# A change to a kernel

A Trainium2 kernel in raw Bass. Each change is traced through the code before it is run; then its result is given, and at the end why.

## The inputs

From the reference program:

~~~python
kernel_name = 'mk_gnn_preln_d2_gnn_r16_206b36'
~~~

The reference program's inputs, by name, type and shape:

~~~text
x: float32 [6250, 128]
src: int32 [200000]
dst: int32 [200000]
edge_attr_16: float32 [200000, 16]
L0_gnn_W1l: float32 [256, 128]
L0_gnn_W1r: float32 [256, 128]
L0_gnn_b1: float32 [256]
L0_gnn_W2l: float32 [128, 256]
L0_gnn_W2r: float32 [128, 256]
L0_gnn_b2: float32 [128]
L0_gnn_gamma: float32 [128]
L0_gnn_beta: float32 [128]
L1_gnn_W: float32 [128, 128]
L1_gnn_W_edge: float32 [16, 128]
L1_gnn_att_src: float32 [4, 32]
L1_gnn_att_dst: float32 [4, 32]
L1_gnn_att_edge: float32 [4, 32]
L1_gnn_bias: float32 [128]
~~~

## The kernel

This version passes the check below. Parts that the changes do not touch are left out, as marked.

~~~python
import itertools
from contextlib import ExitStack
import concourse.bass as bass
import numpy as np
from concourse import mybir
from concourse.alu_op_type import AluOpType as ALU
F32 = mybir.dt.float32
I32 = mybir.dt.int32
BF16 = mybir.dt.bfloat16
I16 = mybir.dt.int16
ACT = mybir.ActivationFunctionType
AX = mybir.AxisListType
DVE_ONLY = (mybir.EngineType.DVE,)
P = 128
N_NODES, D = 6250, 128
N_EDGES, D_EDGE = 200000, 16
D_HID = 256
HEADS, C_HEAD = 4, 32
N_BLK = -(-N_NODES // P)
QUAD = 4
NB = -(-N_BLK // QUAD) * QUAD
TAIL = N_NODES - (N_BLK - 1) * P
J = 15
TRI = 3
NT = J // TRI
MAX_CHUNKS = (N_EDGES + N_BLK * (P - 1)) // P
N_GRP = 2 * -(-MAX_CHUNKS // (2 * J))
KC = -(-N_GRP * J // P)
NK = KC * P
# ... lines 30 to 33 left out
XW = HEADS * HW
MW = XW + 2 * HEADS
# ... lines 36 to 41 left out
NOV = -(-(N_EDGES // P) // P)
NSL = N_BLK + NOV
assert NSL % 2 == 0 and N_BLK % 7 == 0
NG = N_BLK // 7
# ... lines 46 to 61 left out
    def link(self, ins, alone=False):
        self.mark(ins)
        if alone:
            hold(self.eng, self.semaphore, self.count())
        else:
            self.join()
# ... lines 68 to 79 left out
def build(nc, x, src, dst, edge_attr, W1l, W1r, b1, W2l, W2r, b2, gamma, beta,
          W, W_edge, att_src, att_dst, att_edge, bias, out):
    with ExitStack() as top:
        stages = []
        used, stale, kinds = [], [], {}
        def sb(name, shape, dt=F32, at=top):
            return at.enter_context(nc.sbuf_tensor(f"{name}_{len(stages)}", shape, dt))
        def ps(name, shape, at):
            return at.enter_context(nc.psum_tensor(f"{name}_{len(stages)}", shape, F32))
        def sem(name, at, gathers=False):
            for n in itertools.count():
                h = at.enter_context(nc.semaphore(f"{name}_{len(stages)}" + n * "_"))
                assert h.num not in stale
                if kinds.setdefault(h.num, gathers) == gathers:
                    used.append(h.num)
                    return h
# ... lines 96 to 102 left out
        x_keep = nc.dram_tensor("x_keep", [P, NB, D], F32).ap()
        x_tab = nc.dram_tensor("x_tab", [NB * P, XW], F32).ap()
# ... lines 105 to 115 left out
        OHB = sb("OHB", [P, NK], BF16)
        ek4i = sb("ek4i", [P, KC], I32)
        ident = sb("ident", [P, P])
        rowi = sb("rowi", [P, P])
# ... lines 120 to 127 left out
        gam = sb("gam", [P, D])
        bet = sb("bet", [P, D])
        bia = sb("bia", [P, D])
        eps = sb("eps", [P, 1])
        first = sb("first", [P, KC])
# ... lines 133 to 135 left out
        ACC = sb("ACC", [P, NB, MW])
        AE = sb("AE", [P, HEADS, NK])
        XS = ExitStack()
        H = sb("H", [P, NB, XW], F32, XS)
        SPL = sb("SPL", [P, NB, 3, D], BF16, XS)
# ... lines 141 to 148 left out
        X = SPL[:].rearrange("p b s f -> p (b s f)")[:, 0:2 * NB * D].bitcast(F32).rearrange("p (b f) -> p b f", b=NB)
        def stage(body):
            stages.append(body.__name__)
            with ExitStack() as at, nc.Block() as block:
                if stale:
                    @block.sync
                    def _(sp):
                        low = 0
                        while low < len(stale):
                            high = low
                            while high + 1 < len(stale) and stale[high + 1] == stale[high] + 1:
                                high += 1
                            sp.sem_clear(range(stale[low], stale[high] + 1))
                            low = high + 1
# ... lines 163 to 165 left out
        def prepare(at, block):
# ... lines 167 to 174 left out
            s_d = sem("p_d", at)
            s_p = sem("p_p", at)
# ... lines 177 to 179 left out
            s_b = sem("p_b", at)
            s_e = sem("p_e", at)
            s_x = sem("p_x", at)
# ... lines 183 to 187 left out
            s_h = sem("p_h", at)
            NTURN = -(-KC // 4)
            full = N_BLK - 1
# ... lines 191 to 254 left out
            def _(sp):
                sp.dma_start(dst_pad[0:N_EDGES].rearrange("(a b) -> a b", a=400),
                             dst.rearrange("(a b) -> a b", a=400)).then_inc(s_in, 16)
                sp.dma_start(src_pad[0:N_EDGES].rearrange("(a b) -> a b", a=400),
                             src.rearrange("(a b) -> a b", a=400)).then_inc(s_in, 16)
                sp.wait_ge(s_pad, 2)
                sp.dma_start(dst_pad[N_EDGES:].rearrange("(a b) -> a b", b=tail_cols),
                             padt[0:tail_rows, 0:tail_cols]).then_inc(s_in, 16)
                sp.dma_start(src_pad[N_EDGES:].rearrange("(a b) -> a b", b=tail_cols),
                             zero[0:tail_rows, 0:tail_cols]).then_inc(s_in, 16)
                sp.wait_ge(s_in, 64)
                sp.dma_start(rows[:], dst_pad.rearrange("(c p e) -> p c e", p=P, e=P)).then_inc(s_rows, 16)
                sp.dma_start(X[:, 0:full // 2, :], xb[:, 0:full // 2, :]).then_inc(s_x, 16)
                sp.wait_ge(s_z, 1)
                sp.dma_start(X[0:TAIL, full, :], x[full * P:, :]).then_inc(s_x, 16)
                sp.wait_ge(s_d, 14)
                sp.dma_start(KL, KEY[P - 1:P, :]).then_inc(s_kl, 16)
                sp.dma_start(ae_tab[N_EDGES * HEADS:].rearrange("(a b) -> a b", a=16),
                             zero[0:16, :].bitcast(F32)).then_inc(s_at, 16)
                sp.wait_ge(s_at, 16)
            @block.scalar
            def _(act):
# ... lines 277 to 303 left out
            def _(pool):
                pool.memset(padt[:], SENTINEL).then_inc(s_pad, 1)
                pool.memset(zero[:], 0).then_inc(s_pad, 1)
                pool.iota(irow[:], pattern=[[1, P]], base=0, channel_multiplier=0).then_inc(s_io, 1)
                pool.iota(icol[:], pattern=[[0, 1]], base=0, channel_multiplier=1).then_inc(s_io, 1)
                pool.iota(kio, pattern=[[1, NK]], base=0, channel_multiplier=0,
                          allow_small_or_imprecise_dtypes=True).then_inc(s_io, 1)
                pool.iota(kpc[:], pattern=[[P * P, KC]], base=0, channel_multiplier=P,
                          allow_small_or_imprecise_dtypes=True).then_inc(s_io, 1)
                pool.wait_ge(s_d, 4)
                pool.indirect_dma_start(
                    brow[0:N_BLK + 1, :], None, dst_pad.rearrange("(r e) -> r e", e=P),
                    bass.IndirectOffsetOnAxis(ap=t1i[0:N_BLK + 1, :], axis=0)).then_inc(s_g1, 16)
                pool.wait_ge(s_d, 9)
                flat_s = src_pad.rearrange("(o e) -> o e", o=1)
                flat_d = dst_pad.rearrange("(o e) -> o e", o=1)
                for c in range(KC):
                    pool.indirect_dma_start(srows[:, c, :], None, flat_s, bass.IndirectOffsetOnAxis(
                        ap=eki[:, c:c + 1], axis=1)).then_inc(s_gs, 16)
                pool.wait_ge(s_d, 10)
                for c in range(KC):
                    pool.indirect_dma_start(rows[:, c, :], None, flat_d, bass.IndirectOffsetOnAxis(
                        ap=eki[:, c:c + 1], axis=1)).then_inc(s_gd, 16)
                for c in range(KC):
                    pool.indirect_dma_start(nrows[:, c, :], None, flat_d, bass.IndirectOffsetOnAxis(
                        ap=ek1i[:, c:c + 1], axis=1)).then_inc(s_gn, 16)
            @block.vector
            def _(dve):
                own = sem("p_own", at)
                n = [0]
                def link(ins):
                    n[0] += 1
                    ins.then_inc(own, 1)
                    dve.wait_ge(own, n[0])
                steps = [0]
# ... lines 339 to 451 left out
            def _(pe):
# ... lines 453 to 490 left out
        def starts(at, block):
            s_io = sem("l_io", at)
            s_c = sem("l_c", at)
            s_pc = sem("l_pc", at)
            s_t1 = sem("l_t1", at)
            s_b = [sem(f"l_b{k}", at, gathers=True) for k in range(NG)]
# ... lines 497 to 550 left out
            def _(sp):
                for t in range(E_STEPS):
                    if t >= 3:
                        sp.wait_ge(s_ea, t - 2)
                    sp.dma_start(at_in[0:EP, t % 3, :], attr[:, t * ES * D_EDGE:(t + 1) * ES * D_EDGE]
                                 ).then_inc(s_at[t % 3], 16)
                    if t == 8:
                        sp.wait_ge(s_io, 3)
                        sp.dma_start(s_tab[0:NOV * P].rearrange("(t p) q -> t (p q)", p=P), zr[0:NOV, :]
                                     ).then_inc(s_zt, 16)
                        sp.dma_start(r_tab[NOV * P:], zr[:, 0:D]).then_inc(s_zt, 16)
                sp.wait_ge(s_zt, 32)
            @block.gpsimd
            def _(pool):
                pool.iota(dthr, pattern=[[1, NV]], base=0, channel_multiplier=0).then_inc(s_io, 1)
                pool.iota(dcol[:], pattern=[[P, N_BLK]], base=0, channel_multiplier=1,
                          allow_small_or_imprecise_dtypes=True).then_inc(s_io, 1)
                pool.memset(zr, 0.0).then_inc(s_io, 1)
                rows = dst_pad.rearrange("(r e) -> r e", e=P)
                for k in range(NG):
                    pool.wait_ge(s_t1, k + 1)
                    if k >= 3:
                        pool.wait_ge(s_bc, k - 2)
                    for b in range(7):
                        pool.indirect_dma_start(BROW[:, k % 3, b, :], None, rows, bass.IndirectOffsetOnAxis(
                            ap=t1i[:, 7 * k + b:7 * k + b + 1], axis=0)).then_inc(s_b[k], 16)
            @block.scalar
            def _(act):
# ... lines 579 to 605 left out
            def _(pe):
# ... lines 607 to 649 left out
            def _(dve):
# ... lines 651 to 739 left out
        def count_sums(at, block):
# ... lines 741 to 790 left out
            A = [flat_tile(0), flat_tile(1)]
            W8 = N_BLK * 8
            EARLY = 20
            order = list(range(EARLY)) + list(range(N_BLK, NSL)) + list(range(EARLY, N_BLK))
# ... lines 795 to 802 stand in the diff
                    sp.wait_ge(s_ev, UNITS * (i + 1))
                    sp.dma_start(a_tab[t].rearrange("p (h s) -> p h s", h=N_BLK), A[i % 2]).then_inc(s_sv[i % 2], 16)
                    o = i - OV0 - 3
                    if 0 <= o < NOV:
                        sp.wait_ge(s_rp, o + 1)
                        sp.dma_start(r_tab[o * P:(o + 1) * P], RP[:, o % 2]).then_inc(s_rt, 16)
                        sp.wait_ge(s_rt, 16 * (o + 1))
                for u in range(2):
                    sp.wait_ge(s_sv[u], 8 * NSL)
            @block.gpsimd
            def _(pool):
# ... lines 814 to 818 left out
                def rows_behind(k):
                    if k == 0:
                        pool.wait_ge(s_rt, 16 * NOV)
                    if k >= 2:
                        pool.wait_ge(s_oa, k - 1)
                    for b in range(QUAD * k, min(QUAD * k + QUAD, N_BLK)):
                        pool.indirect_dma_start(OVG[:, k % 2, b % QUAD, :], None, r_tab, bass.IndirectOffsetOnAxis(
                            ap=OVG_I[:, b:b + 1], axis=0)).then_inc(s_ov[k % 2], 16)
                done = 0
                for i, t in enumerate(order):
# ... lines 829 to 832 left out
                    pool.indirect_dma_start(srows[:, i % 4, :], None, flat_s, bass.IndirectOffsetOnAxis(
                        ap=EKI[:, t:t + 1], axis=1)).then_inc(s_g[i % 4], 16)
                    if i >= 3 and done < N_BLK:
                        for b in range(done, min(done + 13, N_BLK)):
                            pool.indirect_dma_start(s_tab, bass.IndirectOffsetOnAxis(ap=OVI[:, b:b + 1], axis=0),
                                                    VAL[:, b, :], None).then_inc(s_sc, 16)
                        done += 13
                        if done >= N_BLK:
                            pool.wait_ge(s_sc, 16 * N_BLK)
# ... lines 842 to 849 stand in the diff
                    act.wait_ge(s_tt, i + 1)
                    if i >= 2:
                        act.wait_ge(s_oh, UNITS * (i - 1))
                    act.copy(LH[:, i % 2], psT[:, 0:2 * P]).then_inc(s_lh, 1)
                turned(0)
                for i in range(NSL):
                    for u in range(UNITS):
                        n = UNITS * i + u
                        act.wait_ge(s_bm, n + 1)
                        if u == 0 and i >= 2:
                            act.wait_ge(s_pr, i - 1)
                            act.wait_ge(s_sv[i % 2], 16 * (i // 2))
                        act.copy(A[i % 2][:, :, UN_S * u:UN_S * (u + 1)].rearrange("p h (k s) -> p k h s", k=2),
                                 psA[:, n % 2, :, 0:W8].rearrange("p k (h s) -> p k h s", s=8)).then_inc(s_ev, 1)
                        if u == 2 and i + 1 < NSL:
                            turned(i + 1)
            @block.tensor
            def _(pe):
# ... lines 868 to 893 left out
                def combine(o):
                    pe.wait_ge(s_rs, OV0 + o + 1)
# ... lines 896 to 932 left out
            def _(dve):
# ... lines 934 to 1044 left out
        def hidden(at, block):
# ... lines 1046 to 1050 left out
            s_s = sem("d_s", at)
            s_t = sem("d_t", at)
            s_e = sem("d_e", at)
            s_p = sem("d_p", at)
            s_h = sem("d_h", at)
            s_o = sem("d_o", at)
            s_y = sem("d_y", at)
            s_b = sem("d_b", at)
# ... lines 1059 to 1066 left out
            pt = ps("pt", [P, 2, 512], at)
# ... lines 1068 to 1070 left out
            def _(sp):
                sp.dma_start(b2all[:], b2.rearrange("(o f) -> o f", o=1).to_broadcast([P, D])).then_inc(s_r, 16)
            @block.gpsimd
            def _(pool):
                pool.wait_ge(s_r, 16)
                with pool.Fori(0, NP2) as t:
                    hold(pool, s_s, t + 1)
                    pair = bass.ds(t * PAIR, PAIR)
                    pool.tensor_tensor(H[:, pair, 0:D], H[:, pair, 0:D],
                                       b2all[:, None, :].to_broadcast([P, PAIR, D]), ALU.add).then_inc(s_b, 1)
            @block.scalar
            def _(act):
                def stage_h(t, u):
                    act.copy(H2[:, u], H[:, bass.ds(t * PAIR, PAIR), 0:D]).then_inc(s_s, 1)
                def step(t, u, ahead=True, following=True):
# ... lines 1086 to 1094 left out
                    for m in range(2):
                        last = act.activation(HID[:, u, m], ph[:, u, m * 256:(m + 1) * 256], ACT.Relu,
                                              bias=b1c[:, m:m + 1])
# ... lines 1098 to 1108 left out
            def _(pe):
                def turn(t, u, fresh=False):
                    pe.wait_ge(s_a, t + 1)
                    pe.wait_ge(s_s, t + 1)
                    if not fresh:
                        pe.wait_ge(s_e, t - 1)
# ... lines 1115 to 1117 left out
                    mm.then_inc(s_t, 1)
                def first(t, u):
                    pe.wait_ge(s_e, t + 1)
                    pe.wait_ge(s_h, t)
# ... lines 1122 to 1125 left out
                    mm.then_inc(s_p, 1)
                def second(t, u):
                    pe.wait_ge(s_h, t + 2)
# ... lines 1129 to 1134 left out
                pe.sem_inc(s_p, 1)
                pe.sem_inc(s_h, 1)
                pe.sem_inc(s_o, 2)
# ... lines 1138 to 1150 left out
            def _(dve):
                def mean(t, u):
                    dve.tensor_tensor(A2[:, u], ACC[:, bass.ds(t * PAIR, PAIR), 0:D],
                                      RCNT[:, bass.ds(t * PAIR, PAIR)][:, :, None].to_broadcast([P, PAIR, D]),
                                      ALU.mult).then_inc(s_a, 1)
                def finish(t, u):
# ... lines 1157 to 1161 left out
                    dve.wait_ge(s_b, t + 1)
# ... lines 1163 to 1169 left out
                dve.sem_inc(s_y, 2)
                mean(0, 0)
                mean(1, 1)
                dve.wait_ge(s_t, 1)
                mean(2, 0)
                def step(t, u):
                    dve.wait_ge(s_t, t + 2)
# ... lines 1177 to 1187 left out
        def product_and_norm(at, block):
            NQ = NB // QUAD
# ... lines 1190 to 1194 left out
            s_cm = sem("q_cm", at)
            s_rp = sem("q_rp", at)
            s_rt = sem("q_rt", at)
# ... lines 1198 to 1203 stand in the diff
            s_v = sem("q_v", at)
            s_a = sem("q_a", at)
            s_r = sem("q_r", at)
            s_z = sem("q_z", at)
            s_f = sem("q_f", at)
            s_h = sem("q_h", at)
            s_t = sem("q_t", at)
            s_e = sem("q_e", at)
            s_p = sem("q_p", at)
            s_x = sem("q_x", at)
# ... lines 1214 to 1219 left out
            A = [flat_tile(0), flat_tile(1), A2[:]]
# ... lines 1221 to 1224 left out
            X = sb("X", [P, 3, QUAD, D], F32, at)
# ... lines 1226 to 1231 left out
            U = sb("U", [P, QUAD, D], F32, at)
            V = sb("V", [P, QUAD, D], F32, at)
            HT = sb("HT", [P, QUAD * P], F32, at)
# ... lines 1235 to 1238 left out
            pt = ps("pt", [P, 512], at)
            pw = ps("pw", [P, 2, 512], at)
            pe_a = ps("pe_a", [P, 512], at)
            full = N_BLK - 1
            xb = x[0:full * P].rearrange("(b p) f -> p b f", p=P)
# ... lines 1244 to 1253 stand in the diff
                    if i >= 3:
                        sp.wait_ge(s_pr, i - 2)
                    sp.dma_start(A[i % 3], a_tab[t].rearrange("p (h s) -> p h s", h=N_BLK)).then_inc(s_ld[i % 3], 16)
                    o = i - 5
                    if 0 <= o < NOV:
                        sp.wait_ge(s_rp, o + 1)
                        sp.dma_start(r_tab[o * P:(o + 1) * P], RP[:, o % 2]).then_inc(s_rt, 16)
                        sp.wait_ge(s_rt, 16 * (o + 1))
            @block.gpsimd
            def _(pool):
                def beta(q):
                    n = 1 if q < NQ - 1 else 1
                    pool.wait_ge(s_xl[q % 3], 16 * (q // 3 + n))
                    pool.tensor_tensor(X[:, q % 3], X[:, q % 3], bet[:, None, :].to_broadcast([P, QUAD, D]), ALU.add
                                       ).then_inc(s_b, 1)
                flat = ae_tab.rearrange("(o e) -> o e", o=1)
                def edge_terms(n):
                    if n >= 2:
# ... lines 1272 to 1277 stand in the diff
                pool.wait_ge(s_rt, 16 * NOV)
                for q in range(NQ):
                    if q >= 2:
                        pool.wait_ge(s_oa, q - 1)
                    for b in range(QUAD * q, min(QUAD * q + QUAD, N_BLK)):
                        pool.indirect_dma_start(OVG[:, q % 2, b % QUAD, :], None, r_tab, bass.IndirectOffsetOnAxis(
# ... lines 1284 to 1291 stand in the diff
                    if q >= 3:
                        act.wait_ge(s_xk[q % 3], 16 * (q // 3))
                    if q < NQ - 1:
                        act.dma_start(X[:, q % 3], xb[:, QUAD * q:QUAD * q + QUAD, :]).then_inc(s_xl[q % 3], 16)
                    else:
                        act.dma_start(X[0:TAIL, q % 3, 0], x[full * P:, :]).then_inc(s_xl[q % 3], 16)
                def sqrt(n):
                    act.wait_ge(s_v, n + 1)
                    act.activation(sd[:], nv[:], ACT.Sqrt, bias=eps[:], scale=1.0 / D).then_inc(s_a, 1)
# ... lines 1301 to 1317 stand in the diff
                    act.dma_start(tab[:, QUAD * q:QUAD * q + QUAD, :], H[:, QUAD * q:QUAD * q + QUAD, :]
                                  ).then_inc(s_xt, 16)
                def turned(n):
# ... lines 1321 to 1329 left out
                for i in range(NSL):
                    for q in range(NQ - 1):
                        if i == ends[q] + 1:
# ... lines 1333 to 1345 stand in the diff
                    act.wait_ge(s_xk[k], 16 * ((NQ - k + 2) // 3))
                for k in range(2):
                    act.wait_ge(s_as[k], 16 * ((KC - k + 1) // 2))
            @block.tensor
            def _(pe):
# ... lines 1351 to 1356 left out
                        mm = pe.matmul(psC[:, 0:D], SAME[:, o % 2, 1], RP[:, (o - 1) % 2], start=False, stop=True)
                    mm.then_inc(s_cm, 1)
                def turn(q):
# ... lines 1360 to 1373 stand in the diff
                def turn_edges(n):
                    pe.wait_ge(s_ag[n % 2], 16 * (n // 2 + 1))
                    if n >= 1:
# ... lines 1377 to 1381 left out
                for i in range(NSL):
# ... lines 1383 to 1403 left out
            def _(dve):
                c = Chain(dve, own)
                def rows(i):
# ... lines 1407 to 1409 left out
                    else:
# ... lines 1411 to 1413 left out
                        if o >= 1:
                            dve.tensor_scalar(SAME[:, o % 2, 1], DFREE[:, o], DCOL[:, o - 1:o], lastp[:],
                                              ALU.is_equal, ALU.mult)
                    dve.wait_ge(s_pr, i + 1)
                    dve.tensor_reduce(to, psR[:, i % 2, 0:3 * D].rearrange("p (s f) -> p f s", s=3),
                                      AX.X, ALU.add).then_inc(s_rs, 1)
                def whole(o):
                    dve.wait_ge(s_cm, o + 1)
                    if o >= 2:
# ... lines 1423 to 1454 stand in the diff
                    for n in range(2):
                        dve.tensor_copy(H[:, QUAD * q + 2 * n:QUAD * q + 2 * n + 2, :], o[:, n, :, 0:XW])
                    for n in range(2):
                        last = dve.tensor_copy(ADST[:, QUAD * q + 2 * n:QUAD * q + 2 * n + 2, :], o[:, n, :, XW:])
                    last.then_inc(s_x, 1)
                    dve.wait_ge(s_x, q + 1)
                    quad = slice(QUAD * q, QUAD * q + QUAD)
                    dve.tensor_tensor(SELF[:, quad], H[:, quad].rearrange("p b (h c) -> p b h c", h=HEADS)[:, :, :, C_HEAD],
                                      ADST[:, quad], ALU.add)
                for i in range(NSL):
                    if 1 < i <= NOV + 1:
                        whole(i - 2)
                    for q in range(NQ):
# ... lines 1468 to 1482 left out
        def attention(at, block):
# ... lines 1484 to 1490 left out
            s_c = sem("a_c", at)
            s_kb = sem("a_kb", at)
            s_kc = sem("a_kc", at)
            s_mk = sem("a_mk", at)
            s_tr = sem("a_tr", at)
            s_te = sem("a_te", at)
            s_x = sem("a_x", at)
            s_l = sem("a_l", at)
# ... lines 1499 to 1506 left out
            s_f = sem("a_f", at)
            s_fm = sem("a_fm", at)
            s_fx = sem("a_fx", at)
            s_dl = sem("a_dl", at)
            s_p = sem("a_p", at)
            s_ms = sem("a_ms", at)
# ... lines 1513 to 1518 stand in the diff
            s_ae = sem("a_ae", at)
            AD = sb("AD", [P, HEADS, NK], F32, at)
            ADT = sb("ADT", [NB, HEADS, P], F32, at)
# ... lines 1522 to 1524 left out
            G = sb("G", [P, 3, J, XW], F32, at)
            OH = sb("OH", [P, 4, J, P], F32, at)
            OHT = sb("OHT", [P, J, P], F32, at)
            MSG = sb("MSG", [P, 2, J, MW], F32, at)
# ... lines 1529 to 1547 left out
            pt = ps("pt", [P, 2, 512], at)
# ... lines 1549 to 1554 left out
            rowq = pq[:, 0:P]
# ... lines 1556 to 1558 left out
            OHF = OHT[:].rearrange("p j f -> p (j f)")[0:NB, 0:NK]
            px_l = px[:, 0:R].rearrange("p (h j) -> p h j", h=HEADS)
            pm = pc[:, 192:192 + R].rearrange("p (h j) -> p h j", h=HEADS)
            pf = px[:, 256:256 + HEADS]
# ... lines 1563 to 1566 left out
            def steps(eng, body):
                with eng.Fori(0, N_GRP // UN) as i:
                    for u in range(UN):
                        body(i, u, UN * i + u)
            @block.sync
            def _(sp):
                sp.dma_start(AE[:], ae_t).then_inc(s_ael, 16)
            @block.gpsimd
            def _(pool):
                def step(i, u, g):
                    pool.wait_ge(s_i, g + 1)
                    hold(pool, s_ms, g + 1)
                    for j in range(J):
                        pool.indirect_dma_start(
                            G[:, u % 3, j, :], None, x_tab, bass.IndirectOffsetOnAxis(
                                ap=idx[:, u % 3, j:j + 1], axis=0)).then_inc(s_g[u % 3], 16)
                steps(pool, step)
            @block.scalar
            def _(act):
# ... lines 1586 to 1588 left out
                def turned(g):
                    act.wait_ge(s_x, g + 1)
                    act.copy(ADG[:].rearrange("p j h -> p h j"), AD[:, :, bass.ds(g * J, J)])
                    for n in range(NF):
                        w = min(4, J - 4 * n)
                        act.wait_ge(s_tr, g * NF + n + 1)
                        if n == NF - 1:
                            act.wait_ge(s_mk, g + 1)
                            act.copy(KT[:], pk).then_inc(s_kc, 1)
                        act.copy(OHT[:, 4 * n:4 * n + w, :].rearrange("p a b -> p (a b)"), pt[:, n % 2, 0:w * P]
                                 ).then_inc(s_te, 1)
# ... lines 1600 to 1602 left out
                act.copy(ADT[:].rearrange("b h p -> b (h p)"), pt[0:NB, 0, :]).then_inc(s_ac, 1)
# ... lines 1604 to 1625 left out
            def _(pe):
# ... lines 1627 to 1637 left out
                def spread(g, chunks):
                    if chunks[0] == 0:
                        pe.wait_ge(s_l, g + 1)
                    for j in chunks:
                        if j % 4 == 0:
                            pe.wait_ge(s_te, g * NF + j // 4 + 3)
                        mm = pe.matmul(px_l[:, :, j], OHT[:, j, :], ADG[:, j, :], start=True, stop=True)
                    if chunks[-1] == J - 1:
                        mm.then_inc(s_x, 1)
                def sums(g, u, banks):
                    for t in banks:
                        pe.wait_ge(s_c, (g + 2) * J + (t + 1) * TRI)
# ... lines 1650 to 1654 left out
                pe.sem_inc(s_x, 1)
# ... lines 1656 to 1658 left out
                pe.wait_ge(s_one, 1)
# ... lines 1660 to 1669 left out
                def step(i, u, g):
# ... lines 1671 to 1679 left out
                    pe.wait_ge(s_mp, g + 1)
                    pe.wait_ge(s_ms, g + 3)
# ... lines 1682 to 1692 left out
                    pe.matmul(pf, OH[0:1, u % 4, 0, :], f1[:], start=True, stop=True).then_inc(s_fx, 1)
# ... lines 1694 to 1697 left out
                pe.wait_ge(s_ms, N_GRP + 3)
                pe.wait_ge(s_mp, N_GRP + 1)
                sums(N_GRP - 1, UN - 1, range(NT))
            @block.vector
            def _(dve):
                def one_hot(g, u):
                    dve.tensor_tensor(OH[:, u % 4], rowq[:, None, :].to_broadcast([P, J, P]),
                                      REL[:, bass.ds(g * J, J)][:, :, None].to_broadcast([P, J, P]),
                                      ALU.is_equal).then_inc(s_o, 1)
                def messages(g, u):
                    dve.wait_ge(s_p, g + 2)
                    dve.tensor_tensor(MSG[:, u % 2, :, 0:XW].rearrange(x_l, h=HEADS)[:, :, :, 0:C_HEAD],
                                      G[:, u % 3].rearrange(x_l, h=HEADS)[:, :, :, 0:C_HEAD],
                                      jh(PR)[:, :, :, None].to_broadcast([P, J, HEADS, C_HEAD]),
                                      ALU.mult).then_inc(s_ms, 1)
                def masks(g):
# ... lines 1714 to 1716 left out
                    dve.tensor_scalar(LS[:], KT[:], KT[:, P - 1:P], None, ALU.subtract).then_inc(s_mk, 1)
                def blocks(g, at_):
                    _, v = nc.values_load_multi_w_load_instructions(
                        BLK[0:1, bass.ds(g + 2, 1), at_:at_ + 8], engines=DVE_ONLY, min_val=0, max_val=NB - 1)
                    blk[at_:at_ + 8] = v
                def sums(g, u, chunks):
                    for j in chunks:
                        if j % TRI == 0:
                            dve.wait_ge(s_m, (g + 2) * NT + j // TRI + 1)
                        dve.wait_ge(s_c, (g + 2) * J + j + 3 * TRI)
                        a = ACC[:, bass.ds(blk[j], 1), :]
                        k = (NT * (u + 2) + j // TRI) % 3, (j % TRI) * MW
                        dve.tensor_tensor(a, pu[:, k[0], k[1]:k[1] + MW][:, None, :], a, ALU.add).then_inc(s_c, 1)
                def scale(c, g):
                    dve.wait_ge(s_fx, g + 2)
                    dve.wait_ge(s_c, (g + 2) * J + 3 * TRI)
# ... lines 1733 to 1762 stand in the diff
                n_own = 9
                blocks(-2, 0)
                sums(-2, -2, range(8))
                flat = "o h j -> o (h j)"
                x_l = "p j (h c) -> p j h c"
                def step(i, u, g):
# ... lines 1769 to 1771 left out
                    def row(t, at_, n, k=HEADS):
                        return t[:, bass.ds(g * J + at_, n)][:, None, :].to_broadcast([1, k, n])
# ... lines 1774 to 1779 left out
                    dve.wait_ge(s_x, g + 2)
# ... lines 1781 to 1784 left out
                    dve.scalar_tensor_tensor(L[:], L[:], SLOPE, L[:], ALU.mult, ALU.max).then_inc(s_l, 1)
# ... lines 1786 to 1824 left out
                    dve.wait_ge(s_f, g + 1)
# ... lines 1826 to 1828 left out
                    dve.wait_ge(s_mp, g + 1)
# ... lines 1830 to 1839 left out
                blocks(N_GRP - 2, 8)
                sums(N_GRP - 2, UN - 2, range(8, J))
                messages(N_GRP - 1, UN - 1)
                blocks(N_GRP - 1, 0)
                blocks(N_GRP - 1, 8)
# ... lines 1845 to 1848 left out
        def finish(at, block):
            NQ = NB // QUAD
            s_d = sem("f_d", at)
# ... lines 1852 to 1882 stand in the diff
                wide = RCNT[:, :, None].to_broadcast(shape)
                c.link(dve.tensor_tensor(sl[:], ACC[:, :, XW + HEADS:], wide, ALU.mult))
                c.link(dve.tensor_tensor(sl[:], sl[:], SELF[:], ALU.add))
                c.link(dve.scalar_tensor_tensor(sl[:], sl[:], SLOPE, sl[:], ALU.mult, ALU.max))
                c.link(dve.tensor_tensor(mr[:], ACC[:, :, XW:XW + HEADS], NOEDGE[:, :, None].to_broadcast(shape), ALU.add))
# ... lines 1888 to 1890 left out
                dve.wait_ge(s_e, 1)
                c.link(dve.tensor_tensor(mx[:], Ah[:, :, :, C_HEAD], ex[:, 0], ALU.mult))
                c.link(dve.tensor_tensor(mx[:], mx[:], ex[:, 1], ALU.add))
# ... lines 1894 to 1939 stand in the diff
        "L1_gnn_att_dst", "L1_gnn_att_edge", "L1_gnn_bias"]
def kernel(**inputs):
    import concourse.bacc as bacc
# ... lines 1943 to 1953 left out
~~~

## The check

Each version is built for the chip and then run in the instruction-level simulator with its race detector on. The run must end, and the outputs must be finite and agree with the reference within bounds. A version can fail by a data race, a semaphore race, a deadlock, NaN or inf, wrong values, a read of memory that it has not written, or a refusal by the build. The simulator fills memory that was never written with NaN and refuses most reads of bytes that still belong to an earlier tile.

## Change 1, to the kernel above

~~~diff
--- before.py
+++ after.py
@@ -795,8 +795,9 @@
             OV0, T0 = EARLY, 6
             NQ = NB // QUAD
             BEHIND = OV0 + NOV + 8
-            behind_at = [max(BEHIND + k, QUAD * k + QUAD + NOV + 2) for k in range(NQ - 2)]
-            assert T0 + 4 + NOV <= OV0 + 4 and BEHIND - 1 + NQ <= NSL
+            behind_at = [max(BEHIND + k, QUAD * k + QUAD + NOV + 2) for k in range(NQ - 2)] + [NSL, NSL]
+            fetch_at = [t + 3 for t in behind_at]
+            assert T0 + 4 + NOV <= OV0 + 4 and all(behind_at[k] > behind_at[k - 1] for k in range(1, NQ - 1))
             @block.sync
             def _(sp):
                 for i, t in enumerate(order):
@@ -842,8 +843,11 @@
                             pool.dma_start(TT, s_tab[0:NOV * P].rearrange("(t p) q -> t (p q)", p=P)
                                            ).then_inc(s_tb, 16)
                     for k in range(NQ):
-                        if i == max(BEHIND - 1 + k, behind_at[k - 2] + 1 if k >= 2 else 0):
+                        if i == fetch_at[k]:
                             rows_behind(k)
+                for k in range(NQ):
+                    if fetch_at[k] >= NSL:
+                        rows_behind(k)
             @block.scalar
             def _(act):
                 def turned(i):
@@ -1198,6 +1202,7 @@
             s_ov = [sem(f"q_ov{k}", at, gathers=True) for k in range(2)]
             s_oa = sem("q_oa", at)
             s_xl = [sem(f"q_xl{k}", at) for k in range(3)]
+            s_bi = sem("q_bi", at)
             s_xk = [sem(f"q_xk{k}", at) for k in range(3)]
             s_xt = sem("q_xt", at)
             s_b = sem("q_b", at)
@@ -1244,10 +1249,12 @@
             tab = x_tab.rearrange("(b p) f -> p b f", p=P)
             order = list(range(N_BLK, NSL)) + list(range(N_BLK))
             ends = [NOV + min(QUAD * q + QUAD, N_BLK) - 1 for q in range(NQ)]
-            turns = [NOV + 6 + 3 * n for n in range(KC)]
+            turns = [max(4 * n + 5, NOV + 4 + n if n >= 2 else 0) for n in range(KC)]
             LAST_I = NSL - 1
+            def width(q):
+                return min(QUAD, N_BLK - QUAD * q)
             def blocks(q):
-                return slice(QUAD * q, min(QUAD * q + QUAD, N_BLK))
+                return slice(QUAD * q, QUAD * q + width(q))
             @block.sync
             def _(sp):
                 for i, t in enumerate(order):
@@ -1272,6 +1279,10 @@
                         pool.wait_ge(s_at, n - 1)
                     pool.indirect_dma_start(aer[:, n % 2, :], None, flat, bass.IndirectOffsetOnAxis(
                         ap=ek4i[:, n:n + 1], axis=1)).then_inc(s_ag[n % 2], 16)
+                def bias(q):
+                    pool.wait_ge(s_h, q + 1)
+                    pool.tensor_tensor(X[:, q % 3], X[:, q % 3], bia[:, None, :].to_broadcast([P, QUAD, D]), ALU.add
+                                       ).then_inc(s_bi, 1)
                 beta(0)
                 edge_terms(0)
                 edge_terms(1)
@@ -1284,8 +1295,12 @@
                             ap=OVG_I[:, b:b + 1], axis=0)).then_inc(s_ov[q % 2], 16)
                     if q >= 1:
                         beta(q)
+                    if q >= 2:
+                        bias(q - 2)
                     if q + 2 < KC:
                         edge_terms(q + 2)
+                bias(NQ - 2)
+                bias(NQ - 1)
             @block.scalar
             def _(act):
                 def load(q):
@@ -1301,17 +1316,19 @@
                     act.wait_ge(s_r, n + 1)
                 def norm(q):
                     sqrt(2 * q)
-                    for b in range(QUAD):
+                    for b in range(width(q)):
                         last = act.activation(U[:, b], ACC[:, QUAD * q + b, 0:D], ACT.Identity, bias=sh[:, 0, b:b + 1],
                                               scale=rs[:, 0, b:b + 1])
                     last.then_inc(s_z, 1)
                     sqrt(2 * q + 1)
                     if q >= 1:
                         act.wait_ge(s_t, q)
-                    for b in range(QUAD):
+                    for b in range(width(q)):
                         last = act.activation(V[:, b], X[:, q % 3, b], ACT.Relu, bias=sh[:, 1, b:b + 1],
                                               scale=rs[:, 1, b:b + 1])
                     last.then_inc(s_h, 1)
+                def keep(q):
+                    act.wait_ge(s_bi, q + 1)
                     act.dma_start(x_keep[:, QUAD * q:QUAD * q + QUAD, :], X[:, q % 3]).then_inc(s_xk[q % 3], 16)
                 def store(q):
                     act.wait_ge(s_x, q + 1)
@@ -1333,13 +1350,17 @@
                             norm(q)
                         if i == ends[q] + 2 and q + 2 < NQ:
                             load(q + 2)
+                        if i == ends[q] + 4:
+                            keep(q)
                         if i == ends[q] + 5:
                             store(q)
                     if i in turns:
                         turned(turns.index(i))
                 norm(NQ - 1)
                 for q in range(NQ):
-                    if ends[q] + 5 >= NSL or q == NQ - 1:
+                    if ends[q] + 4 >= NSL:
+                        keep(q)
+                    if ends[q] + 5 >= NSL:
                         store(q)
                 act.wait_ge(s_xt, 16 * NQ)
                 for k in range(3):
@@ -1360,14 +1381,14 @@
                     pe.wait_ge(s_h, q + 1)
                     if q >= 1:
                         pe.wait_ge(s_e, q)
-                    for b in range(QUAD):
+                    for b in range(width(q)):
                         mm = pe.transpose(pt[:, b * P:b * P + P], V[:, b], ident[:])
                     mm.then_inc(s_t, 1)
                 def weigh(q):
                     pe.wait_ge(s_e, q + 1)
                     if q >= 1:
                         pe.wait_ge(s_x, q)
-                    for b in range(QUAD):
+                    for b in range(width(q)):
                         mm = pe.matmul(pw[:, b // 2, (b % 2) * WA:(b % 2 + 1) * WA], HT[:, b * P:b * P + P],
                                        WX[:], start=True, stop=True)
                     mm.then_inc(s_p, 1)
@@ -1423,32 +1444,33 @@
                         dve.wait_ge(s_rt, 16 * (o - 1))
                     dve.tensor_copy(RP[:, o % 2], psC[:, 0:D]).then_inc(s_rp, 1)
                 def normed(q):
-                    w = min(QUAD, N_BLK - QUAD * q)
+                    w = width(q)
                     dve.wait_ge(s_ov[q % 2], 16 * (QUAD * (q // 2) + w))
                     dve.wait_ge(s_rs, NOV + QUAD * q + w)
                     a = ACC[:, blocks(q), 0:D]
                     dve.tensor_tensor(a, a, OVG[:, q % 2, 0:w], ALU.add).then_inc(s_oa, 1)
                     dve.wait_ge(s_oa, q + 1)
-                    for b in range(QUAD * q, QUAD * q + QUAD):
+                    for b in range(QUAD * q, QUAD * q + w):
                         a = ACC[:, b, 0:D]
                         last = dve.scalar_tensor_tensor(a, a, RCNT[:, b:b + 1], H[:, b, 0:D], ALU.mult, ALU.add)
                     c.link(last)
-                    for b in range(QUAD):
+                    for b in range(w):
                         last = dve.bn_stats(st[:, b], ACC[:, QUAD * q + b, 0:D])
                     c.link(last)
                     scales(dve, c, st, ms[:], nv[:], rs[:, 0], sh[:, 0], sd[:], s_v, s_a, s_r, 2 * q)
                     dve.wait_ge(s_z, q + 1)
-                    c.link(dve.tensor_tensor(U[:], U[:], gam[:, None, :].to_broadcast([P, QUAD, D]), ALU.mult))
+                    c.link(dve.tensor_tensor(U[:, 0:w], U[:, 0:w], gam[:, None, :].to_broadcast([P, w, D]), ALU.mult))
                     dve.wait_ge(s_b, q + 1)
-                    dve.tensor_tensor(X[:, q % 3], X[:, q % 3], U[:], ALU.add).then_inc(s_f, 1)
+                    dve.tensor_tensor(X[:, q % 3, 0:w], X[:, q % 3, 0:w], U[:, 0:w], ALU.add).then_inc(s_f, 1)
                     dve.wait_ge(s_f, q + 1)
-                    for b in range(QUAD):
+                    for b in range(w):
                         last = dve.bn_stats(st[:, b], X[:, q % 3, b])
                     c.link(last)
                     scales(dve, c, st, ms[:], nv[:], rs[:, 1], sh[:, 1], sd[:], s_v, s_a, s_r, 2 * q + 1)
                 def turned(q):
                     dve.wait_ge(s_t, q + 1)
-                    dve.tensor_copy(HT[:], pt[:]).then_inc(s_e, 1)
+                    w = width(q) * P
+                    dve.tensor_copy(HT[:, 0:w], pt[:, 0:w]).then_inc(s_e, 1)
                 def store(q):
                     dve.wait_ge(s_p, q + 1)
                     o = pw[:, :, 0:2 * WA].rearrange("p a (b w) -> p a b w", b=2)
@@ -1513,6 +1535,7 @@
             s_mp = sem("a_mp", at)
             s_one = sem("a_one", at)
             s_ael = sem("a_ael", at)
+            s_zero = sem("a_zero", at)
             s_at = sem("a_at", at)
             s_ac = sem("a_ac", at)
             s_ad = sem("a_ad", at)
@@ -1733,30 +1756,27 @@
                     a = ACC[:, bass.ds(blk[0], 1), 0:XW].rearrange("p a (h c) -> p (a h) c", h=HEADS)
                     c.mark(dve.scalar_tensor_tensor(a, pf[:, :, None].to_broadcast([P, HEADS, HW]), 1.0, a,
                                                     ALU.add, ALU.mult))
-                dve.sem_inc(s_ms, 2)
+                for signal, n in ((s_ms, 2), (s_te, 2), (s_mk, 1), (s_l, 1)):
+                    dve.sem_inc(signal, n)
+                dve.tensor_copy(OHF, OHB[0:NB, :]).then_inc(s_one, 1)
+                dve.tensor_copy(rowq, rowi[:]).then_inc(s_zero, 1)
+                dve.wait_ge(s_zero, 1)
+                one_hot(0, 0)
+                one_hot(1, 1)
                 dve.memset(MS[:], -BIG)
                 dve.memset(last_m[:], -BIG)
                 dve.memset(aa[:], -BIG)
                 dve.memset(ab[:], -BIG)
                 dve.memset(wb[:], -BIG)
-                dve.memset(OH[:, 2:4], 0.0)
-                dve.memset(MSG[:], 0.0)
-                dve.memset(G[:, 2], 0.0)
                 dve.memset(PR, 0.0)
-                dve.tensor_copy(rowq, rowi[:])
                 dve.memset(pf, 0.0)
-                dve.tensor_copy(OHF, OHB[0:NB, :])
-                dve.memset(ACC[:], 0.0).then_inc(s_one, 1)
-                dve.wait_ge(s_one, 1)
-                dve.sem_inc(s_c, 3 * TRI)
-                dve.sem_inc(s_fx, 1)
-                dve.sem_inc(s_te, 2)
-                dve.sem_inc(s_mk, 1)
-                dve.sem_inc(s_l, 1)
-                dve.sem_inc(s_p, 1)
-                dve.sem_inc(s_mp, 1)
-                one_hot(0, 0)
-                one_hot(1, 1)
+                dve.memset(OH[:, 2:4].bitcast(BF16), 0.0)
+                dve.memset(MSG[:].bitcast(BF16), 0.0)
+                dve.memset(G[:, 2].bitcast(BF16), 0.0)
+                dve.memset(ACC[:].bitcast(BF16), 0.0).then_inc(s_zero, 1)
+                dve.wait_ge(s_zero, 2)
+                for signal, n in ((s_c, 3 * TRI), (s_fx, 1), (s_p, 1), (s_mp, 1)):
+                    dve.sem_inc(signal, n)
                 masks(0)
                 dve.wait_ge(s_ael, 16)
                 blk = [None] * 16
@@ -1852,31 +1872,33 @@
             s_m = sem("f_m", at)
             s_e = sem("f_e", at)
             s_o = sem("f_o", at)
+            s_ab = sem("f_ab", at)
+            s_s = sem("f_s", at)
             s_t = sem("f_t", at)
+            s_x = [sem(f"f_x{k}", at) for k in range(NQ)]
             shape = [P, NB, HEADS]
             sl = sb("sl", shape, F32, at)
             mr = sb("mr", shape, F32, at)
             mx = sb("mx", shape, F32, at)
             de = sb("de", [P, 2, NB, HEADS], F32, at)
             ex = sb("ex", [P, 2, NB, HEADS], F32, at)
-            SIX = 6
-            assert NQ % SIX == 1
-            A = sb("A", [P, SIX, QUAD, D], F32, at)
-            B = sb("B", [P, SIX, QUAD, D], F32, at)
-            s_b = sem("f_b", at)
-            s_ab = sem("f_ab", at)
-            s_s = sem("f_s", at)
+            A = sb("A", [P, 2, QUAD, D], F32, at)
+            B = sb("B", [P, 2, QUAD, D], F32, at)
             X = sb("X", [P, NB, D], F32, at)
             H = sb("H", [P, NB, XW], F32, at)
-            s_x = sem("f_x", at)
-            s_h = sem("f_h", at)
             Hh = H[:].rearrange("p b (h c) -> p b h c", h=HEADS)
             Ah = ACC[:, :, 0:XW].rearrange("p b (h c) -> p b h c", h=HEADS)
+            tab = x_tab.rearrange("(b p) f -> p b f", p=P)
+            def blocks(q):
+                return slice(QUAD * q, min(QUAD * q + QUAD, N_BLK))
             @block.scalar
             def _(act):
-                act.dma_start(H[:], x_tab.rearrange("(b p) f -> p b f", p=P)).then_inc(s_h, 16)
+                for q in range(4):
+                    act.dma_start(H[:, blocks(q), :], tab[:, blocks(q), :]).then_inc(s_x[q], 16)
                 act.wait_ge(s_m, 1)
                 act.activation(ex[:], de[:], ACT.Exp).then_inc(s_e, 1)
+                for q in range(4, NQ):
+                    act.dma_start(H[:, blocks(q), :], tab[:, blocks(q), :]).then_inc(s_x[q], 16)
             @block.vector
             def _(dve):
                 c = Chain(dve, s_o)
@@ -1894,46 +1916,48 @@
                 c.link(dve.reciprocal(mx[:], mx[:]))
                 dve.tensor_tensor(ex[:, 0], ex[:, 0], mx[:], ALU.mult)
                 c.link(dve.tensor_tensor(ex[:, 1], ex[:, 1], mx[:], ALU.mult), alone=True)
-                dve.wait_ge(s_h, 16)
-                def by(n, quad):
-                    return ex[:, n, quad, :][:, :, :, None].to_broadcast([P, QUAD, HEADS, C_HEAD])
+                def by(n, q):
+                    w = blocks(q).stop - blocks(q).start
+                    return ex[:, n, blocks(q), :][:, :, :, None].to_broadcast([P, w, HEADS, C_HEAD])
                 def heads(t):
                     return t.rearrange("p b (h c) -> p b h c", h=HEADS)
-                def steps(first, n):
-                    quad = [bass.ds((first + m) * QUAD, QUAD) for m in range(n)]
-                    for m in range(n):
-                        dve.tensor_tensor(heads(A[:, m]), Ah[:, quad[m], :, 0:C_HEAD], by(0, quad[m]), ALU.mult)
-                        dve.tensor_tensor(heads(B[:, m]), Hh[:, quad[m], :, 0:C_HEAD], by(1, quad[m]), ALU.mult
-                                          ).then_inc(s_ab, 1)
-                    for m in range(n):
-                        dve.wait_ge(s_ab, first + m + 1)
-                        dve.tensor_tensor(A[:, m], A[:, m], B[:, m], ALU.add).then_inc(s_s, 1)
-                    for m in range(n):
-                        dve.wait_ge(s_b, first + m + 1)
-                        dve.wait_ge(s_s, first + m + 1)
-                        dve.tensor_tensor(X[:, quad[m], :], X[:, quad[m], :], A[:, m], ALU.add).then_inc(s_d, 1)
-                    dve.wait_ge(s_d, first + n)
-                with dve.Fori(0, NQ // SIX) as i:
-                    steps(SIX * i, SIX)
-                steps(NQ - 1, 1)
-            @block.gpsimd
-            def _(pool):
-                pool.wait_ge(s_x, 16)
-                with pool.Fori(0, NQ) as i:
-                    x4 = X[:, bass.ds(i * QUAD, QUAD), :]
-                    pool.tensor_tensor(x4, x4, bia[:, None, :].to_broadcast([P, QUAD, D]), ALU.add).then_inc(s_b, 1)
+                def pieces(q):
+                    w = blocks(q).stop - blocks(q).start
+                    return A[:, q % 2, 0:w], B[:, q % 2, 0:w]
+                def weigh(q):
+                    a, b = pieces(q)
+                    dve.tensor_tensor(heads(a), Ah[:, blocks(q), :, 0:C_HEAD], by(0, q), ALU.mult)
+                    dve.wait_ge(s_x[q], 32)
+                    dve.tensor_tensor(heads(b), Hh[:, blocks(q), :, 0:C_HEAD], by(1, q), ALU.mult).then_inc(s_ab, 1)
+                def add(q):
+                    a, b = pieces(q)
+                    dve.wait_ge(s_ab, q + 1)
+                    dve.tensor_tensor(a, a, b, ALU.add).then_inc(s_s, 1)
+                def finish_quad(q):
+                    a, b = pieces(q)
+                    dve.wait_ge(s_s, q + 1)
+                    x = X[:, blocks(q), :]
+                    dve.tensor_tensor(x, x, a, ALU.add).then_inc(s_d, 1)
+                weigh(0)
+                for q in range(NQ):
+                    if q >= 1:
+                        finish_quad(q - 1)
+                    add(q)
+                    if q + 1 < NQ:
+                        weigh(q + 1)
+                finish_quad(NQ - 1)
             @block.sync
             def _(sp):
                 full = N_BLK - 1
                 o = out[0:full * P].rearrange("(b p) f -> p b f", p=P)
-                sp.dma_start(X[:], x_keep).then_inc(s_x, 16)
-                with sp.Fori(0, full // QUAD) as i:
-                    sp.wait_ge(s_d, i + 1)
-                    quad = bass.ds(i * QUAD, QUAD)
-                    sp.dma_start(o[:, quad, :], X[:, quad, :]).then_inc(s_t, 16)
+                for q in range(NQ):
+                    sp.dma_start(X[:, blocks(q), :], x_keep[:, blocks(q), :]).then_inc(s_x[q], 16)
+                for q in range(NQ - 1):
+                    sp.wait_ge(s_d, q + 1)
+                    sp.dma_start(o[:, blocks(q), :], X[:, blocks(q), :]).then_inc(s_t, 16)
                 sp.wait_ge(s_d, NQ)
                 sp.dma_start(out[full * P:, :], X[0:TAIL, full, :]).then_inc(s_t, 16)
-                sp.wait_ge(s_t, 16 * (full // QUAD + 1))
+                sp.wait_ge(s_t, 16 * NQ)
         stage(finish)
 _INS = ["x", "src", "dst", "edge_attr_16", "L0_gnn_W1l", "L0_gnn_W1r", "L0_gnn_b1", "L0_gnn_W2l", "L0_gnn_W2r",
         "L0_gnn_b2", "L0_gnn_gamma", "L0_gnn_beta", "L1_gnn_W", "L1_gnn_W_edge", "L1_gnn_att_src",
~~~

### Trace

1. The hunks in order.
- `count_sums`: `behind_at` gains `[NSL, NSL]`, a new `fetch_at`, a changed assert; pool `rows_behind(k)` moves to `fetch_at[k]`, with a tail loop.
- `product_and_norm`: new `s_bi`, earlier `turns`, `width(q)`; pool `bias(q)` on X; act `norm` narrowed, `keep(q)` split off; PE `turn`/`weigh` and DVE `normed`/`turned` narrowed.
- `attention`: new `s_zero`; DVE preamble reordered, zero memsets on bf16 views, some `sem_inc` earlier.
- `finish`: per-quad semaphores `s_x[q]`, A and B two slots deep, no pool part, unrolled loops.

2. Constants: N_BLK 49, NB 52, NQ 13, TAIL 106, NOV 13, NSL 62, KC 13. With OV0 = 20, BEHIND = 41. `behind_at` is 41..48 for k = 0..7, then 51, 55, 59, 62, 62. The assert over k = 1..11 ends with 62 > 59 and holds; 23 <= 24 holds. `fetch_at` is 44..51, 54, 58, 62, 65, 65, so k = 10, 11, 12 fall to the tail loop and every k is fetched once.

3. Can the later fetch deadlock? Fetch 0 stands behind pool's gather i = 44, into `srows[:, i % 4]`, whose slot was last used by step 40; the consumer at 41 waits for it. Fetch 10 comes after gather 61, whose slot belonged to step 57, before 59. Fetch 12 waits `s_oa >= 11`, met by consumer 10. The exact slot wait is left out, but four slots allow a distance of three. Distinct consumer steps are also what the new assert guards.

4. `turns`: 5, 9, 19, 20, 21, 25, ..., 53. Are the gathers issued by then? `edge_terms(0)` and `(1)` precede the `s_rt` wait on pool. `edge_terms(2)` needs `s_rt` 208, whose last store is sp step 17, and turn 2 is at 19. `edge_terms(4)` is in pool trip 2: `s_oa >= 1`, `beta(2)` from load(2) at act step 18, `bias(0)` from norm(0) at 17, `s_at >= 3` from turn 2 at 19. Turn 4 is at 21. For a middle n, load(n-2) is at 4n+2 and norm(n-4) at 4n-7, both before 4n+5. The order is kept.

5. Does `keep` close a cycle? load(q) waits for the store of q-3. keep(q-3) is at act step 4q+8, load(q) at 4q+10. bias(q-3) is in pool trip q-1, which needs load(q-1) at 4q+6 and an edge turn already done. For q = 12: keep(9) at 56, load(12) at 58. ends[10]+4 = 60 is inside the loop; keep(11) and keep(12) follow `norm(NQ - 1)`, and pool ends with bias(11), bias(12). No cycle.

6. Who orders X around `bias`? Act reads X for the ReLU and increments `s_h` on the last activation; bias waits `s_h >= q+1`. DVE's statistics of X come before through `s_v`. The DMA out waits `s_bi`. The stored value contains the bias once, and `finish` no longer adds it. `bia` is a persistent tensor; its load is left out.

7. Last quad, width 1: V block 0, pt columns 0..127 and one matmul in pw are new. DVE `store` still copies four blocks, so pw blocks 1..3 hold quad 11's products: written, finite, ordered by `s_p`. They reach only blocks 49..51, which hold no node. `scales` likewise finds old `st` entries. X blocks 1..3 for q = 12 are slot 0's quad 9 data, also written. This closes.

8. Attention preamble. PE now passes `s_one` after only the OHF copy, which is the operand it plausibly needs. Pool gathers G slots 0 and 1 on `s_ms` = 2; slot 2 needs 3, which comes from messages(-1) after the memsets. PE `sums(-2)` waits `s_c >= 3`, and `s_c` is raised only after `wait_ge(s_zero, 2)`, covering OH[:, 2:4], MSG and ACC. Rowq has its own `s_zero` wait before `one_hot`. The bf16 views of zero are SBUF only and give the same bytes.

9. Is PSUM bank `px` safe? `pf` is `px[:, 256:260]`, and `spread` writes `px_l` in `px[:, 0:60]`. DVE's `memset(pf, 0.0)` formerly preceded the `s_l` increment; now `s_l` comes first. The Trainium skill says in the PSUM page that engines must be kept apart by bank and quadrant. spread(0) also waits `s_te >= 3`, which needs the one-hot and the act copy but not the memset. What could still order it is PE's `sums(-2)` on `s_c`: DVE consumes `sums(-2, -2, range(8))` before its first step, so PE must issue three of those banks, plausibly in its preamble ahead of spread(0). Lines 1660 to 1679 that decide are left out; the suspicion stays open.

10. `finish`: each `s_x[q]` gets 16 from act and 16 from sp, and DVE waits 32, the full total of both, so no partial count can pass. Act's first four loads precede the Exp wait and the rest follow; DVE's wait on `s_e` depends on none of them. H is read only in loaded blocks, the last being block 48 alone. `x_keep` and X use matching slices. Stores 0..11 plus the tail give 13 increments, equal to 16 * NQ.

11. A slots: trip q issues finish_quad(q-1), which reads A[(q-1) % 2], then add(q), then weigh(q+1), which writes the same slot. The old loop waited on `s_d`; the new one has no such wait. It is a later write after an earlier read on one engine. The Trainium skill states that VectorE is strict FIFO and that the next op starts after the pipe drains; its warning concerns a read after a write. The RAW pairs have waits on `s_ab` and `s_s`. B was read by add(q-1), and finish_quad(q-1) waited `s_s >= q`. This closes on the printed lines.

12. Weighing: loops, counts and shapes agree. The riskiest new access is the `pf` memset beside spread(0), probably closed by the late `s_c` increments through `sums(-2)`. A pass is forecast with real doubt, and a PSUM bank race is the likely alternative.

Verdict before the run: it passes the check (chance of passing: 62 in 100).

### Result

The version failed with a data race.

~~~text
PsumBankConflict: PSUM bank conflict (core 0): PE WRITE(px_6) and the earlier DVE WRITE(px_6) both use PSUM bank 5, partitions 0-31, and nothing orders them: the earlier instruction is DVE instruction #2486 and engine PE is only synchronized with DVE instructions through #2478.
Prior Instruction I-28453 : DVE Memset out=[dt.float32@px_6_set+256:[[512, 128], [1, 4]]] mode=Const constant=0 
Current Instruction I-27065 :  PE Matmult wait:S[a_te_6]>=3 out=[dt.float32@px_6_set:[[512, 128], [15, 4]]] in=[dt.float32@ADG_6_set:[[60, 128], [1, 4]], dt.float32@OHT_6_set:[[1920, 128], [1, 128]]] start_tensor_calc=True stop_tensor_calc=True tile_size=(128, 128) tile_position=(0, 0) 
~~~

## Trying a fix

Step 9's suspicion is the fault: `I-28453` is `dve.memset(pf, 0.0)`, DVE #2486, and `I-27065` is `spread`'s write to `px_6`. Counting back, #2478 is `one_hot(0, 0)`. The clear must precede the copy that raises `s_one`, which PE awaits, so the early increments can stay.

~~~diff
--- before.py
+++ after.py
@@ -1759,4 +1759,5 @@
                 for signal, n in ((s_ms, 2), (s_te, 2), (s_mk, 1), (s_l, 1)):
                     dve.sem_inc(signal, n)
+                dve.memset(pf, 0.0)
                 dve.tensor_copy(OHF, OHB[0:NB, :]).then_inc(s_one, 1)
                 dve.tensor_copy(rowq, rowi[:]).then_inc(s_zero, 1)
@@ -1770,5 +1771,4 @@
                 dve.memset(wb[:], -BIG)
                 dve.memset(PR, 0.0)
-                dve.memset(pf, 0.0)
                 dve.memset(OH[:, 2:4].bitcast(BF16), 0.0)
                 dve.memset(MSG[:].bitcast(BF16), 0.0)
~~~

PE passes `pe.wait_ge(s_one, 1)` before `spread`, and `s_one` is now raised by a DVE instruction behind the `pf` clear, so the clear is inside the prefix PE has synchronized with. No count or allocation changes. The `rowq` copy still precedes `one_hot(0, 0)`. The doubt left is in what the failure hid: the other late memsets against left-out PE and act lines, and the rewritten `finish`. That weighs less than the closed fault. Chance of passing: 80 in 100.

The patched version failed with a data race.

~~~text
RaceCondition: Single-core race (core 0)
WRITE(A_7) without proper synchronization with prior op READ(A_7) which is DVE instruction #7187, but this WRITE is only synchronized with DVE instructions through #7186.
Prior Instruction I-34137 : DVE TensorTensor wait:S[f_s_7]>=1 out=[dt.float32@X_7_set:[[6656, 128], [1, 512]]] in=[dt.float32@X_7_set:[[6656, 128], [1, 512]], dt.float32@A_7_set:[[1024, 128], [1, 512]]] op=AluOpType.add  update:S[f_d_7____]++1
Current Instruction I-34140 : DVE TensorTensor out=[dt.float32@A_7_set:[[1024, 128], [1, 512]]] in=[dt.float32@ACC_0_set+1120:[[7280, 128], [140, 4], [33, 4], [1, 32]], dt.float32@ex_7_set+32:[[416, 128], [1, 16], [0, 32]]] op=AluOpType.mult 
~~~

### A second try, on top of the first

The first fault is gone: the run is past the `px_6` bank conflict and stops in `finish`, at a second one it hid. `I-34137`, DVE #7187, is `finish_quad(0)`: its output starts at block 0 of `X_7`, and it reads slot 0 of `A_7`. `I-34140` is the first product of `weigh(2)`, which writes that slot; DVE is synchronized only through #7186, which is `add(0)` by its `s_s` wait. Trip 1 issues `finish_quad(0)`, `add(1)`, `weigh(2)` with no wait on `s_d` between them. Step 11 saw the missing wait and closed it wrongly on FIFO order. The rewrite dropped `dve.wait_ge(s_d, first + n)`. `weigh(q)` must await `finish_quad(q - 2)`, that is `s_d >= q - 1`. B needs nothing: its reader `add(q - 2)` is covered by the `s_s` wait in `finish_quad(q - 2)`.

~~~diff
--- before.py
+++ after.py
@@ -1927,4 +1927,6 @@
                 def weigh(q):
                     a, b = pieces(q)
+                    if q >= 2:
+                        dve.wait_ge(s_d, q - 1)
                     dve.tensor_tensor(heads(a), Ah[:, blocks(q), :, 0:C_HEAD], by(0, q), ALU.mult)
                     dve.wait_ge(s_x[q], 32)
~~~

`weigh(q + 1)` waits for count q, and `finish_quad(q - 1)`, issued earlier in the same trip, raises `s_d` to q, so the wait can always be met. The first one is `s_d >= 1` before `weigh(2)`. All pairs on A, B and X then have a wait, and the increments of `s_ab`, `s_s` and `s_d` stay ordered. Only the rest of `finish` and the final comparison are untested, so a pass is likely. Chance of passing: 88 in 100.

The patched version passed the check.

The run confirms both orders together: the early `pf` clear and the `s_d` wait. The patched version was not run on a chip. It removes both reported faults and keeps the two-slot A; `weigh(q + 1)` now waits for `finish_quad(q - 1)`. The first try also rests on left-out lines, since the calls of `spread` are not printed; that the next run got past the `px_6` conflict does not by itself show that they stand behind `pe.wait_ge(s_one, 1)`, since the clear now also precedes `one_hot(0, 0)`, #2478, with which PE was already synchronized. The second try's "#7186, which is `add(0)` by its `s_s` wait" is false: #7186 is `weigh(1)`'s B product, known through the `s_ab` wait in `add(1)`.

## Why change 1 failed

Two engines need an order whenever they share a PSUM bank and quadrant, even at disjoint columns; the message and the PSUM page of the Trainium skill agree. Before the change the `pf` memset stood ahead of the ACC memset that carried `s_one`, and `s_te` and `s_l` were raised after that. The third unit of `s_te` likely depends only on `one_hot(0, 0)`, so it does not cover the memset. On a chip an overlap would raise `PSUM_COLLISION` and could drop the memset's write, so harm is possible, depending on timing; not run.

The second rule: the check lets DVE write a slot again only when a wait or an explicit drain covers the slot's last reader, although that reader is a DVE instruction too. The old loop had this from its `s_d` wait after each group. In the new one, DVE's waits reached only to the product before `finish_quad(0)`, the instruction that reads the slot. Whether this reuse would go wrong on a chip is not shown: `add(1)` stands between the reader and the write, and only the check's refusal was seen.

The trace in hindsight. Step 9 found the exact pair, then let it go. It assumed that PE runs `sums(-2)` before spread(0) ("plausibly in its preamble"), so that `s_c` would order the memset. No printed line puts it there. The printed guards of `spread` are `s_l` and `s_te`; both were freed from the memset by the change, while `s_one` moved ahead of it. Step 8 had checked `s_one` only for OHF, although it formerly covered `pf` too.

Step 4 misplaces norm(n-4): `ends[q] + 1` gives 4n+1, not 4n-7. It is still before 4n+5.

Step 11 named the missing `s_d` wait and argued it away from FIFO order and the drain. The Trainium skill's Vector page also says that a next op which is not held starts earlier, so the drain is no proof that the read is complete. Step 12 ranked only the `pf` question as open.

To carry over. When a startup signal is moved ahead of part of the initialisation it used to cover, list every write left behind it, including writes to other columns of a PSUM bank, and find, for each that meets another engine's access, the wait that still orders the two; an order presumed in unseen lines does not close the question. Do the same for a dropped wait on a reused slot: in this check DVE's queue order does not replace it, but a wait that already covers the last reader does, as for B.
